# A change to a kernel

A Trainium2 kernel in raw Bass. Each change is traced through the code before it is run; then its result is given, and at the end why.

## The inputs

The reference program's inputs, by name, type and shape:

~~~text
r_item_emb_d128: float32 [2048, 128]
r_item_id: int32 [2048]
r_likes_level: int32 [2048]
r_views_level: int32 [2048]
r_item_seq: int32 [2048, 50]
L0_rec_item_table: float32 [91718, 128]
L0_rec_cate_table: float32 [11, 128]
L0_rec_mm_w: float32 [128, 128]
L0_rec_mm_b: float32 [128]
L0_rec_mm_ln_g: float32 [128]
L0_rec_mm_ln_b: float32 [128]
L0_rec_aw1: float32 [512, 64]
L0_rec_ab1: float32 [64]
L0_rec_aw2: float32 [64, 1]
L0_rec_ab2: float32 [1]
L0_rec_se_w1: float32 [5, 2]
L0_rec_se_b1: float32 [2]
L0_rec_se_w2: float32 [2, 5]
L0_rec_se_b2: float32 [5]
L0_rec_bil_W: float32 [4, 128, 128]
L0_rec_cross_K: float32 [2, 1920, 1920]
L0_rec_cross_bias: float32 [2, 1920]
L0_rec_w1: float32 [1920, 512]
L0_rec_b1: float32 [512]
L0_rec_ln1g: float32 [512]
L0_rec_ln1b: float32 [512]
L0_rec_w2: float32 [512, 256]
L0_rec_b2: float32 [256]
L0_rec_ln2g: float32 [256]
L0_rec_ln2b: float32 [256]
L0_rec_w3: float32 [256, 1]
L0_rec_b3: float32 [1]
~~~

## The kernel

This version passes the check below. Parts that the changes do not touch are left out, as marked.

~~~python
from contextlib import ExitStack
import concourse.bass as bass
from concourse import mybir
ALU = mybir.AluOpType
ACT = mybir.ActivationFunctionType
AX = mybir.AxisListType
F32 = mybir.dt.float32
F32R = mybir.dt.float32r
I32 = mybir.dt.int32
P = 128
EMB = 128
SEQ = 50
HID = 64
FIELDS = 5
FEATS = FIELDS + FIELDS * (FIELDS - 1) // 2
TILES = (4, 4, 4, 4)
CHUNKS = len(TILES)
BASE = tuple(sum(TILES[:c]) for c in range(CHUNKS))
TPC = max(TILES)
NB = TPC * P
GRP = 10
SUB = 5
NG = SEQ // GRP
KG = 5
# ... lines 25 to 32 stand in the diff
LEAST = -3.0e38
MASKED = -1.0e9
DMA = 16
ROWS = {}
_at = 0
for _name, _n in (("mm_b", EMB), ("mm_g", EMB), ("mm_lb", EMB), ("ab1", HID), ("aw2", HID), ("b1", H1),
                  ("b2", H2), ("se_w1", 2 * FIELDS), ("se_b1", 2), ("se_w2", 2 * FIELDS), ("se_b2", FIELDS),
                  ("ab2", 1), ("b3", 1)):
    ROWS[_name] = (_at, _at + _n)
    _at += _n
NROWS = _at
IMG_ROWS = ROWS["ab1"][0]
COLS = {}
_at = 0
for _name, _n in (("g1", 4), ("lb1", 4), ("g2", 2), ("lb2", 2), ("w3", 2), ("cb", 2 * FEATS), ("ab1t", 1), ("aw2h", 2)):
    COLS[_name] = (_at, _at + _n)
    _at += _n
NCOLS = _at
BLOCKS = 2 * FEATS * UNITS
STREAM = BLOCKS + FEATS
STEPS = 2 * FEATS
GROUP_STEPS = {
    4: [[1 + 6 * j + g for g in range(NG)] for j in range(4)],
    3: [[1 + 8 * j + g + g // 3 for g in range(NG)] for j in range(3)],
    2: [[1 + 12 * j + 2 * g for g in range(NG)] for j in range(2)],
}
class Step:
    def __init__(self, chunk, k):
        self.chunk, self.k = chunk, k
        self.layer, self.n = (None, None) if chunk is None else divmod(k, FEATS)
# ... lines 63 to 65 left out
        self.fc = TILES[chunk - 1] if chunk else 0
def make_plan():
    lead = 3
    open_steps = lead + NG * TILES[0] + 5
# ... lines 70 to 73 left out
    for j in range(TILES[0]):
        where.append([lead + NG * j + g for g in range(NG)])
    for c in range(1, CHUNKS):
        at = open_steps + STEPS * (c - 1)
        where += [[at + k for k in ks] for ks in GROUP_STEPS[TILES[c]]]
    for t, ks in enumerate(where):
# ... lines 80 to 85 left out
        if t >= SBUFS:
            assert max(s - 5, 0) > where[t - SBUFS][-1] + 4
    return plan[:open_steps], [plan[open_steps + STEPS * c:open_steps + STEPS * (c + 1)] for c in range(CHUNKS)]
LOADS = ((0, 8), (8, FEATS))
SPLITS = {4: (0, 1), 5: (2, 3), 6: (4,), 7: (5,), 8: (6,), 9: (7,), 10: (8, 9), 11: (10,), 12: (11,), 13: (12,), 14: (13,)}
def link(eng, sem, ins):
    ins.then_inc(sem, 1)
    eng.wait_ge(sem, 1).then_inc(sem, -1)
def build(nc, idx_d, table_d, cate_d, embT_d, rows_d, cols_d, mmw_d, aw1_d, bil_d, kx_d, w1_d, w2_d, out_d, ntiles):
    assert sum(TILES) == ntiles
    with ExitStack() as ctx:
        def sb(name, shape, dt=F32):
            return ctx.enter_context(nc.sbuf_tensor(name, shape, dt))
        def ps(name, shape):
            return ctx.enter_context(nc.psum_tensor(name, shape, F32))
        def sem(name):
            return ctx.enter_context(nc.semaphore(name))
        dnn_d = nc.dram_tensor("dnn_scratch", (ntiles, P, FEATS, P), F32, kind="Internal").ap()
        img_d = nc.dram_tensor("img_scratch", (ntiles, P, EMB), F32, kind="Internal").ap()
        xps = ps("xps", [P, BANKS + 1, 512])
        FCB = BANKS
        mps = xps[:, FCB, :]
        aps = ps("aps", [P, 2 * 512])
        tps = aps[:, 0:SUB * P]
        gps = aps[:, SUB * P:(SUB + 1) * P]
# ... lines 111 to 129 stand in the diff
        hidT = sb("hidT", [P, SUB * P])
        idx_all = sb("idx_all", [P, ntiles, SEQ + 3], I32)
        S = sb("S", [P, SBUFS, FIELDS, EMB])
        tT = sb("tT", [P, 2, P])
        negT = sb("negT", [P, 2, P])
        keep = sb("keep", [P, 2, SEQ])
        mbias = sb("mbias", [P, 2, SEQ])
        sc = sb("sc", [P, NG, GRP])
        pw = sb("pw", [P, GRP])
        nmax = sb("nmax", [P, NG])
        corr = sb("corr", [P, NG])
        gsum = sb("gsum", [P, NG])
        rsum = sb("rsum", [P, NG])
        tiny = sb("tiny", [P, 35])
        cb = tiny[:, 0:2]
        avec = tiny[:, 2:3]
        aconst = tiny[:, 3:4]
        gmax = tiny[:, 4:5]
        rinv = tiny[:, 6:7]
        eps = tiny[:, 8:9]
        se2 = tiny[:, 17:19]
        z5 = tiny[:, 19:24]
        g5 = tiny[:, 24:29]
        fstats = tiny[:, 29:35]
        acc = sb("acc", [P, 2, EMB])
        hist = sb("hist", [P, EMB])
        tgt = sb("tgt", [P, EMB])
        fmv = sb("fmv", [P, TPC, 2])
        fsd = sb("fsd", [P, TPC])
        frstd = sb("frstd", [P, TPC])
        se10 = sb("se10", [P, 2 * FIELDS])
        dn = sb("dn", [P, TPC * H1 // P, P])
        h1 = dn[:].rearrange("p f b -> p (f b)").rearrange("p (t n) -> p t n", t=TPC)
        def h1_T(j):
            return h1[:, j, :].rearrange("p (k b) -> p k b", b=P)
        def h2(j):
            return h1[:, j, 0:H2]
        def pairs(T):
            return [range(2 * q, min(2 * q + 2, T)) for q in range((T + 1) // 2)]
        def g2T(js, k):
            return h1[:, js[0]:js[-1] + 1, H2 + k * P:H2 + (k + 1) * P]
        logits = sb("logits", [P, ntiles])
        probs = sb("probs", [P, ntiles])
        ident = sb("ident", [P, P])
        rows = sb("rows", [P, NROWS - IMG_ROWS])
        cols = sb("cols", [P, NCOLS])
        A3 = sb("A3", [P, HID])
        A02 = sb("A02", [P, 2 * HID])
# ... lines 178 to 184 stand in the diff
        img_mv = eT[:, 1, 6 * ntiles:8 * ntiles].rearrange("p (t s) -> p t s", s=2)
        img_sd = eT[:, 1, 8 * ntiles:9 * ntiles]
        def row(name):
            a, b = ROWS[name]
            return rows[:, a - IMG_ROWS:b - IMG_ROWS]
        def col(name, k, n=1):
            a, _ = COLS[name]
            return cols[:, a + k:a + k + n]
        consts_in = sem("consts_in")
        late_in = sem("late_in")
        consts_ok = sem("consts_ok")
        ident_ok = sem("ident_ok")
        ident_z = sem("ident_z")
        idx_in = sem("idx_in")
        img_in = sem("img_in")
        img_mm = sem("img_mm")
        img_var = sem("img_var")
        img_sd_ready = sem("img_sd_ready")
        img_norm = sem("img_norm")
        img_gelu = sem("img_gelu")
        img_stored = sem("img_stored")
        img_landed = [sem(f"img_landed{i}") for i in range(SBUFS)]
        act_done = sem("act_done")
        dve_done = sem("dve_done")
        raw_landed = [sem(f"raw_landed{i}") for i in range(WRING)]
# ... lines 210 to 213 left out
        hi_done = sem("hi_done")
        w_ready = sem("w_ready")
        x_ready = sem("x_ready")
# ... lines 217 to 220 left out
        xhi_done = sem("xhi_done")
# ... lines 222 to 237 left out
        scaled = sem("scaled")
# ... lines 239 to 250 left out
        se_ready = sem("se_ready")
        seT_ready = sem("seT_ready")
        dn_full = sem("dn_full")
        h1n_ready = sem("h1n_ready")
        fT_ready = sem("fT_ready")
        g_ready = sem("g_ready")
        fmm_ready = sem("fmm_ready")
        h2n_ready = sem("h2n_ready")
        logits_ready = sem("logits_ready")
        lexp_ready = sem("lexp_ready")
        probs_ready = sem("probs_ready")
        probsT_ready = sem("probsT_ready")
        res_ready = sem("res_ready")
        out_stored = sem("out_stored")
        NCONST = 4
        opening, chunks = make_plan()
        TOTAL = CHUNKS * STREAM
        def width(w):
            return KG * P if w % STREAM < BLOCKS else H1
        def raw_slot(w):
            return w % WRING
        def split_slot(w):
            return w % RING
        def span(c):
# ... lines 275 to 280 stand in the diff
        @block.sync
        def _(sp):
            sp.dma_start(idx_all[:], idx_d).then_inc(idx_in, DMA)
            sp.dma_start(dn[:].rearrange("p f b -> p (f b)"), embT_d).then_inc(img_in, DMA)
            sp.dma_start(mmw, mmw_d).then_inc(img_in, DMA)
            sp.dma_start(img_rows.rearrange("p q n -> p (q n)"), rows_d[:, 0:IMG_ROWS]).then_inc(img_in, DMA)
            sp.dma_start(rows[:], rows_d[:, IMG_ROWS:NROWS]).then_inc(consts_in, DMA)
            sp.dma_start(cols[:], cols_d).then_inc(consts_in, DMA)
            sp.dma_start(aw1, aw1_d.rearrange("(q p) n -> p q n", p=P)).then_inc(consts_in, DMA)
            sp.dma_start(bil[:], bil_d.rearrange("i d e -> d i e")).then_inc(late_in, DMA)
            sp.dma_start(w2[:], w2_d.rearrange("(k p) n -> p k n", p=P)).then_inc(late_in, DMA)
            for w in range(TOTAL):
                if w >= WRING:
                    sp.wait_ge(w_free, 1).then_inc(w_free, -1)
                b = w % STREAM
                src = kx_d[b] if b < BLOCKS else w1_d[(b - BLOCKS) * P:(b - BLOCKS + 1) * P, :]
                sp.dma_start(raw[:, raw_slot(w), 0:width(w)], src).then_inc(raw_landed[raw_slot(w)], DMA)
            sp.wait_ge(res_ready, 1).then_inc(res_ready, -1)
            sp.dma_start(out_d, tgt[0:ntiles, :]).then_inc(out_stored, DMA)
            sp.wait_ge(out_stored, DMA)
        @block.gpsimd
        def _(pool):
            nc.gpsimd.memset(ident[:], 0.0).then_inc(ident_z, 1)
            pool.wait_ge(ident_z, 1).then_inc(ident_z, -1)
# ... lines 305 to 328 left out
        def _(pe):
            mm = nc.tensor.matmul
            def images():
                pe.wait_ge(img_in, 3 * DMA)
                for t in range(ntiles):
                    last = mm(xps[:, t // 4, (t % 4) * P:(t % 4 + 1) * P], dn[:, t, :], mmw, start=True, stop=True)
# ... lines 335 to 349 left out
            def hidden():
                pe.wait_ge(te_ready, 1).then_inc(te_ready, -1)
                for a, b in ((0, 512), (512, SUB * P)):
                    if a:
                        pe.wait_ge(hscore_free, 1).then_inc(hscore_free, -1)
                    for u in range(2):
                        last = mm(hsum[u * HID:(u + 1) * HID, a:b], A12[:], eT[:, u, a:b], start=True, stop=False)
                    if b == SUB * P:
                        last.then_inc(eT_free, 2)
                    for u in range(2):
                        last = mm(hsum[u * HID:(u + 1) * HID, a:b], A3[:], teT[:, u, a:b], start=False, stop=True)
                last.then_inc(h_ready, 1)
            def score():
                pe.wait_ge(hid_ready, 1).then_inc(hid_ready, -1)
                for s in range(SUB):
                    last = mm(hscore[:, 2 * s:2 * s + 2], hidT[:, s * P:(s + 1) * P], col("aw2h", 0, 2), start=True, stop=True)
# ... lines 366 to 384 left out
            def products(c, layer, n, kg):
                Xh, Xl = (X0h, X0l) if layer == 0 else (X1h, X1l)
                T = TILES[c]
                out = by_tile(xps[:, n % BANKS, :], c)
                if kg == 0:
                    pe.wait_ge(bank_free, 1).then_inc(bank_free, -1)
                w = c * STREAM + (layer * FEATS + n) * UNITS + kg
                low = raw_slot(w)
                pe.wait_ge(w_ready, 1).then_inc(w_ready, -1)
                for i in range(KG):
                    k = kg * KG + i
                    if n == 0:
                        pe.wait_ge(x_ready, 1).then_inc(x_ready, -1)
                    wh, wl = Wh[:, split_slot(w), i * P:(i + 1) * P], Wl[:, low, i * P:(i + 1) * P]
                    m0 = mm(out, wh, Xh[:, 0:T, k, :], start=(k == 0), stop=False)
                    m1 = mm(out, wh, Xl[:, 0:T, k, :], start=False, stop=False)
                    m2 = mm(out, wl, Xh[:, 0:T, k, :], start=False, stop=(k == FEATS - 1))
                    if i == 0:
                        m0.then_inc(split_free, 1)
                        if c and layer == 0 and n == 0 and kg == 0:
# ... lines 405 to 409 left out
            def w1_products(c):
                T = TILES[c]
                assert T > 1
                tiles = [b for b in (0, 1, 3, 2) if b < T]
                for k in range(FEATS):
                    pe.wait_ge(w_ready, 1).then_inc(w_ready, -1)
                    pe.wait_ge(x_ready, 1).then_inc(x_ready, -1)
                    w = c * STREAM + BLOCKS + k
                    s, low = split_slot(w), raw_slot(w)
                    for b in tiles:
                        if k == 0 and b < BANKS:
# ... lines 421 to 423 left out
                        out = xps[:, b, :]
                        xh, xl = X0h[:, b, k, :], X0l[:, b, k, :]
# ... lines 426 to 437 left out
                for b in range(T, BANKS):
                    pe.wait_ge(bank_free, 1).then_inc(bank_free, -1)
            def fc_turn1(j, bank=FCB):
# ... lines 441 to 443 left out
                for k in range(H1 // P):
                    last = nc.tensor.transpose(xps[:, bank, k * P:(k + 1) * P], h1[:, j, k * P:(k + 1) * P], ident[:])
                last.then_inc(fT_ready, 1)
            def fc_w2(j, bank=FCB):
# ... lines 448 to 450 left out
                for k in range(H1 // P):
                    last = mm(xps[:, bank, 0:H2], h1_T(j)[:, k, :], w2[:, k, :], start=(k == 0), stop=(k == H1 // P - 1))
                last.then_inc(fmm_ready, 1)
            def fc_turn2(js, bank=FCB):
# ... lines 455 to 457 left out
                for k in range(H2 // P):
                    for i, j in enumerate(js):
                        at = (len(js) * k + i) * P
                        last = nc.tensor.transpose(xps[:, bank, at:at + P], h2(j)[:, k * P:(k + 1) * P], ident[:])
                last.then_inc(fT_ready, 1)
            def fc_w3(T):
                pe.wait_ge(g_ready, len(pairs(T))).then_inc(g_ready, -len(pairs(T)))
                pe.wait_ge(bank4_free, 1).then_inc(bank4_free, -1)
                for j in range(T):
                    for k in range(H2 // P):
                        last = mm(mps[:, j:j + 1], g2T([j], k)[:, 0, :], col("w3", k), start=(k == 0),
# ... lines 469 to 486 left out
            def step(p):
                T, k = p.fc, p.k
                products(p.chunk, p.layer, p.n, 0)
# ... lines 490 to 503 left out
                products(p.chunk, p.layer, p.n, 1)
# ... lines 505 to 508 left out
                products(p.chunk, p.layer, p.n, 2)
# ... lines 510 to 528 left out
            T = TILES[-1]
# ... lines 530 to 539 left out
            nc.tensor.transpose(xps[0:ntiles, FCB, 0:P], probs[:, :], ident[:]).then_inc(probsT_ready, 1)
        @block.scalar
        def _(act):
            af = nc.scalar.activation
            def done(ins):
                link(act, act_done, ins)
            def images():
                act.wait_ge(img_var, 1).then_inc(img_var, -1)
                af(img_sd, img_mv[:, :, 1], ACT.Sqrt, bias=eps[:]).then_inc(img_sd_ready, 1)
                act.wait_ge(img_norm, 1).then_inc(img_norm, -1)
                flat = dn[:].rearrange("p t n -> p (t n)")
                af(flat, flat, ACT.Gelu).then_inc(img_gelu, 1)
# ... lines 552 to 557 left out
            def copy_eT(u, swing=None):
                act.wait_ge(tp_ready, 1).then_inc(tp_ready, -1)
                act.wait_ge(eT_free, 1).then_inc(eT_free, -1)
                if swing is not None:
                    done(af(tT[:, swing % 2, :], gps, ACT.Copy))
                    act.sem_inc(tT_ready, 1)
                done(af(eT[:, u, :], tps, ACT.Copy))
                act.sem_inc(tp_free, 1)
                act.sem_inc(eT_ready, 1)
            def copy_tT(t):
                act.wait_ge(tp_ready, 1).then_inc(tp_ready, -1)
                done(af(tT[:, t % 2, :], gps, ACT.Copy))
                act.sem_inc(tp_free, 1)
                act.sem_inc(tT_ready, 1)
            def exps(g):
                act.wait_ge(sc_ready, 1).then_inc(sc_ready, -1)
                if g:
                    af(corr[:, g:g + 1], nmax[:, g - 1:g], ACT.Exp, scale=-1.0, bias=nmax[:, g:g + 1])
                done(af(pw[:], sc[:, g, :], ACT.Exp, bias=nmax[:, g:g + 1], accum_out=gsum[:, g:g + 1]))
                act.sem_inc(p_ready, 1)
            def weigh(g):
                for s in range(GRP):
                    x = e[:, g * GRP + s, :]
                    last = af(x, x, ACT.Copy, scale=pw[:, s:s + 1])
                last.then_inc(weighed, 1)
            def tail_gate():
                act.wait_ge(gate_ready, 1).then_inc(gate_ready, -1)
                af(g5[:], g5[:], ACT.Exp, scale=-1.0).then_inc(gexp_ready, 1)
            def tail_copy(t):
                if 0 < t <= TILES[0]:
                    act.wait_ge(dn_free, 1).then_inc(dn_free, -1)
                elif t:
                    act.wait_ge(dnn_stored, DMA * (t - TILES[0]))
                act.wait_ge(tp_ready, 1).then_inc(tp_ready, -1)
                done(af(dn[:, 0:FIELDS, :].rearrange("p s b -> p (s b)"), tps, ACT.Copy))
                act.sem_inc(tp_free, 1)
                act.sem_inc(S_free, 1)
                act.sem_inc(seT_ready, 1)
            def tail_store(t):
                act.wait_ge(dn_full, 1).then_inc(dn_full, -1)
                act.dma_start(dnn_d[t], dn[:, 0:FEATS, :]).then_inc(dnn_stored, DMA)
            def tail_hi(j):
                act.wait_ge(dn_full, 1).then_inc(dn_full, -1)
                af(X0h[:, j, :, :], dn[:, 0:FEATS, :], ACT.Copy).then_inc(hi_done, 1)
# ... lines 602 to 615 stand in the diff
                    if k == a:
# ... lines 617 to 627 stand in the diff
            def fc_gelu1(j, bank=FCB):
                act.wait_ge(fT_ready, 1).then_inc(fT_ready, -1)
                for k in range(H1 // P):
                    last = af(h1_T(j)[:, k, :], xps[:, bank, k * P:(k + 1) * P], ACT.Gelu, scale=col("g1", k), bias=col("lb1", k))
                done(last)
                if bank == FCB:
                    act.sem_inc(bank4_free, 1)
                act.sem_inc(g_ready, 1)
            def fc_gelu2(js, bank=FCB):
                act.wait_ge(fT_ready, 1).then_inc(fT_ready, -1)
                n = len(js)
                for k in range(H2 // P):
                    last = af(g2T(js, k), xps[:, bank, n * k * P:n * (k + 1) * P].rearrange("p (t b) -> p t b", t=n),
                              ACT.Gelu, scale=col("g2", k), bias=col("lb2", k))
                done(last)
                if bank == FCB:
# ... lines 644 to 651 stand in the diff
                if p.summed:
                    exps(p.summed[1])
                    weigh(p.summed[1])
                if p.gate is not None:
                    tail_gate()
                if p.lift is not None:
                    tail_copy(p.lift)
                if p.grp:
                    copy_eT(0)
                    copy_eT(1, p.swing)
                elif p.swing is not None:
                    copy_tT(p.swing)
                if p.pair is not None:
                    tail_hi(p.pair)
            def step(p):
                c, k, T = p.chunk, p.k, p.fc
                if c and k == 0:
                    r_hi(c, FEATS - 1)
                unit(c, 3 * k)
                if p.fetch is not None:
                    head_fetch(p.fetch)
                if p.summed:
                    exps(p.summed[1])
                    weigh(p.summed[1])
                if p.n or p.layer:
                    x_hi(*((c, p.layer, p.n - 1) if p.n else (c, 0, FEATS - 1)))
# ... lines 678 to 690 left out
                if p.pair is not None:
                    tail_store(p.pair)
                if p.grp:
                    copy_eT(1, p.swing)
                elif p.swing is not None:
                    copy_tT(p.swing)
                unit(c, 3 * k + 2)
                if T and k in (1, T + 2):
                    fc_sd(T)
            def w1_stage(c):
                for k in range(FEATS):
                    unit(c, BLOCKS + k)
                    if k == 0:
                        x_hi(c, 1, FEATS - 1)
                    if c + 1 < CHUNKS:
                        if k == 0:
                            rows_load(c + 1)
                        for r in SPLITS.get(k, ()):
                            r_hi(c + 1, r)
            act.sem_inc(S_free, SBUFS)
            act.sem_inc(tp_free, 1)
            act.sem_inc(eT_free, 2)
            act.wait_ge(consts_ok, 1).then_inc(consts_ok, -1)
            images()
# ... lines 715 to 722 stand in the diff
                w1_stage(c)
            T = TILES[-1]
            fc_sd(T)
            for j in range(T):
                fc_gelu1(j, j)
            fc_sd(T)
            for q, js in enumerate(pairs(T)):
                fc_gelu2(js, q)
            act.wait_ge(logits_ready, 1).then_inc(logits_ready, -1)
            af(probs[:], logits[:], ACT.Exp, scale=-1.0).then_inc(lexp_ready, 1)
        @block.vector
        def _(dve):
            v = nc.vector
            def done(ins):
                link(dve, dve_done, ins)
            def images():
                dve.wait_ge(img_mm, 1).then_inc(img_mm, -1)
                psum = xps[:].rearrange("p k n -> p (k n)").rearrange("p (t n) -> p t n", n=EMB)
                def wide(q):
                    return img_rows[:, q:q + 1, :].to_broadcast([P, ntiles, EMB])
                done(v.tensor_tensor(dn[:], psum, wide(0), ALU.add))
                for t in range(ntiles):
                    last = v.bn_stats(img_stats[:, t, :], dn[:, t, :])
                done(last)
# ... lines 747 to 751 left out
                for t in range(ntiles):
                    last = v.tensor_scalar(dn[:, t, :], dn[:, t, :], img_mv[:, t, 0:1], img_sd[:, t:t + 1],
                                           ALU.subtract, ALU.mult)
                done(last)
                done(v.tensor_tensor(dn[:], dn[:], wide(1), ALU.mult))
                v.tensor_tensor(dn[:], dn[:], wide(2), ALU.add).then_inc(img_norm, 1)
            def head_aim(t):
# ... lines 759 to 761 left out
                done(v.tensor_tensor(tgt[:], S[:, b, 2, :], S[:, b, 3, :], ALU.add))
                dve.sem_inc(tgt_ready, 1)
                done(v.tensor_scalar(keep[:, par, :], idx_all[:, t, 0:SEQ], 0.0, None, ALU.not_equal))
                done(v.tensor_scalar(mbias[:, par, :], idx_all[:, t, 0:SEQ], 0.0, MASKED, ALU.is_equal, ALU.mult))
            def head_neg(t):
                par = t % 2
                dve.wait_ge(m_ready, 1).then_inc(m_ready, -1)
                done(v.tensor_scalar(negT[:, par, :], mps[:, P:2 * P], col("ab1t", 0), -1.0, ALU.add, ALU.mult))
                done(v.tensor_scalar(cb[:, par:par + 1], mps[:, 2 * P:2 * P + 1], aconst[:], None, ALU.add))
                dve.sem_inc(bank4_free, 1)
            def times_target(t):
                par = t % 2
                dve.wait_ge(eT_ready, 2).then_inc(eT_ready, -2)
                v.tensor_tensor(teT[:].rearrange("p u (s b) -> p (u s) b", b=P), eT[:].rearrange("p u (s b) -> p (u s) b", b=P),
                                tT[:, par:par + 1, :].to_broadcast([P, GRP, P]), ALU.mult).then_inc(te_ready, 1)
# ... lines 777 to 781 left out
            def softmax_max(t, g):
# ... lines 783 to 785 left out
                done(v.scalar_tensor_tensor(out=sc[:, g, :], in0=hscore, scalar=cb[:, par:par + 1], in1=keep[:, par, k],
                                            op0=ALU.add, op1=ALU.mult))
                dve.sem_inc(hscore_free, 1)
                done(v.tensor_tensor(sc[:, g, :], sc[:, g, :], mbias[:, par, k], ALU.add))
                done(v.tensor_reduce(gmax[:], sc[:, g, :], AX.X, ALU.max))
                before = nmax[:, g - 1:g] if g else -LEAST
                v.tensor_scalar(nmax[:, g:g + 1], gmax[:], -1.0, before, ALU.mult, ALU.min).then_inc(sc_ready, 1)
            def softmax_sum(g):
# ... lines 794 to 796 left out
                else:
                    done(v.scalar_tensor_tensor(out=rsum[:, g:g + 1], in0=rsum[:, g - 1:g], scalar=corr[:, g:g + 1],
                                                in1=gsum[:, g:g + 1], op0=ALU.mult, op1=ALU.add))
                if g == NG - 1:
                    done(v.reciprocal(rinv[:], rsum[:, g:g + 1]))
            def history(t, g):
# ... lines 803 to 806 left out
                done(v.tensor_reduce(hist[:] if g else acc[:, par, :], x, AX.X, ALU.add))
                dve.sem_inc(e_free, 1)
                if g:
                    done(v.scalar_tensor_tensor(out=acc[:, par, :], in0=acc[:, par, :], scalar=corr[:, g:g + 1],
                                                in1=hist[:], op0=ALU.mult, op1=ALU.add))
            def tail_fold(t):
                b = t % SBUFS
                done(v.tensor_scalar(S[:, b, 4, :], acc[:, t % 2, :], rinv[:], None, ALU.mult))
                done(v.tensor_reduce(z5[:], S[:, b, :, :], AX.X, ALU.add))
                w1v = row("se_w1").rearrange("p (j f) -> p j f", j=2)
                done(v.scalar_tensor_tensor(out=se10[:].rearrange("p (j f) -> p j f", j=2),
                                            in0=z5[:].rearrange("p (o f) -> p o f", o=1).to_broadcast([P, 2, FIELDS]),
                                            scalar=1.0 / EMB, in1=w1v, op0=ALU.mult, op1=ALU.mult))
                done(v.tensor_reduce(se2[:], se10[:].rearrange("p (j f) -> p j f", j=2), AX.X, ALU.add))
                done(v.tensor_tensor(se2[:], se2[:], row("se_b1"), ALU.add))
                done(v.tensor_scalar(se2[:], se2[:], 0.0, None, ALU.max))
                w2v = row("se_w2").rearrange("p (f j) -> p f j", j=2)
                done(v.tensor_tensor(se10[:].rearrange("p (f j) -> p f j", j=2),
                                     se2[:].rearrange("p (o j) -> p o j", o=1).to_broadcast([P, FIELDS, 2]), w2v, ALU.mult))
                done(v.tensor_reduce(g5[:], se10[:].rearrange("p (f j) -> p f j", j=2), AX.X, ALU.add))
                done(v.tensor_tensor(g5[:], g5[:], row("se_b2"), ALU.add))
                dve.sem_inc(gate_ready, 1)
            def tail_gate_apply(t):
                b = t % SBUFS
                dve.wait_ge(gexp_ready, 1).then_inc(gexp_ready, -1)
                done(v.tensor_scalar(g5[:], g5[:], 1.0, None, ALU.add))
                done(v.reciprocal(g5[:], g5[:]))
                done(v.tensor_tensor(S[:, b, :, :], S[:, b, :, :],
                                     g5[:].rearrange("p (f o) -> p f o", o=1).to_broadcast([P, FIELDS, EMB]), ALU.mult))
                dve.sem_inc(se_ready, 1)
            def tail_pairs():
                dve.wait_ge(m_ready, 1).then_inc(m_ready, -1)
                at = FIELDS
                for i in range(4):
                    n = FIELDS - 1 - i
                    v.tensor_tensor(dn[:, at:at + n, :], dn[:, i + 1:FIELDS, :],
                                    mps[:, i * P:(i + 1) * P].rearrange("p (o b) -> p o b", o=1).to_broadcast([P, n, P]),
                                    ALU.mult).then_inc(dve_done, 1)
                    at += n
                dve.wait_ge(dve_done, 4).then_inc(dve_done, -4)
                dve.sem_inc(bank4_free, 1)
                dve.sem_inc(dn_full, 1)
            def tail_lo(j):
                dve.wait_ge(hi_done, 1).then_inc(hi_done, -1)
                hi = X0h[:, j, :, :].bitcast(F32)
                done(v.tensor_tensor(X0l[:, j, :, :], dn[:, 0:FEATS, :], hi, ALU.subtract))
                dve.sem_inc(dn_free, 1)
            def w_lo(w):
                rs, slot, n = raw_slot(w), split_slot(w), width(w)
                dve.wait_ge(hi_done, 1).then_inc(hi_done, -1)
                v.tensor_tensor(Wl[:, rs, 0:n], raw[:, rs, 0:n], Wh[:, slot, 0:n].bitcast(F32),
                                ALU.subtract).then_inc(lo_done, 1)
            def w_out():
                dve.wait_ge(lo_done, 1).then_inc(lo_done, -1)
                dve.sem_inc(w_ready, 1)
# ... lines 862 to 886 stand in the diff
            def x_lo(c, layer, n):
# ... lines 888 to 899 stand in the diff
                done(v.bn_aggr(fmv[:, j, :], fstats[:]))
            def fc_rstd(T):
                dve.wait_ge(fsd_ready, 1).then_inc(fsd_ready, -1)
                done(v.reciprocal(frstd[:, 0:T], fsd[:, 0:T]))
            def fc_norm(j, x):
                return v.tensor_scalar(x, x, fmv[:, j, 0:1], frstd[:, j:j + 1], ALU.subtract, ALU.mult)
            def fc_norms1(T):
                fc_rstd(T)
                for j in range(T):
                    fc_norm(j, h1[:, j, :]).then_inc(h1n_ready, 1)
            def fc_bias2(j, bank=FCB):
                dve.wait_ge(fmm_ready, 1).then_inc(fmm_ready, -1)
                done(v.tensor_tensor(h2(j), xps[:, bank, 0:H2], row("b2"), ALU.add))
                if bank == FCB:
                    dve.sem_inc(bank4_free, 1)
            def fc_norms2(T):
                fc_rstd(T)
                for js in pairs(T):
                    if len(js) > 1:
                        done(fc_norm(js[0], h2(js[0])))
                    fc_norm(js[-1], h2(js[-1])).then_inc(h2n_ready, 1)
            def fc_logits(c):
                dve.wait_ge(fmm_ready, 1).then_inc(fmm_ready, -1)
                done(v.tensor_scalar(logits[:, BASE[c]:BASE[c] + TILES[c]], mps[:, 0:TILES[c]], row("b3"), None, ALU.add))
                dve.sem_inc(bank4_free, 1)
            def h1_bias(b):
                done(v.tensor_tensor(h1[:, b, :], xps[:, b, :], row("b1"), ALU.add))
                dve.sem_inc(bank_free if b < BANKS else bank4_free, 1)
            def h1_rest(c):
                dve.wait_ge(mm_done, 1).then_inc(mm_done, -1)
                for b in range(1, TILES[c]):
                    h1_bias(b)
                if TILES[c] < BANKS:
                    dve.sem_inc(bank_free, BANKS - TILES[c])
            def opening_step(p):
                if p.neg is not None:
                    head_neg(p.neg)
                if p.summed:
                    softmax_max(*p.summed)
                if p.open:
                    hidden_max(p.open[0])
                if p.summed:
                    history(*p.summed)
                if p.pair is not None:
                    tail_pairs()
                if p.grp:
                    times_target(p.grp[0])
                if p.gate is not None:
                    tail_gate_apply(p.gate)
                if p.fold is not None:
                    tail_fold(p.fold)
                if p.aim is not None:
                    head_aim(p.aim)
                if p.pair is not None:
                    tail_lo(p.pair)
            def step(p):
                c, k, T = p.chunk, p.k, p.fc
                prev = (c, p.layer, p.n - 1) if p.n else (c, 0, FEATS - 1) if p.layer else None
# ... lines 958 to 964 stand in the diff
                    h1_rest(c - 1)
                unit(c, 3 * k)
                if prev:
                    x_scale(*prev)
                unit_out(c, 3 * k)
                if T and 3 <= k < T + 3:
                    fc_bias2(k - 3)
                if p.neg is not None:
                    head_neg(p.neg)
                if prev:
                    x_end(*prev)
                if T and k == T + 2:
                    fc_stats(T - 1, h2(T - 1))
                    dve.sem_inc(fvar_ready, 1)
                if p.open:
                    hidden_max(p.open[0])
                if p.summed:
                    history(*p.summed)
                unit(c, 3 * k + 1)
                if prev:
                    x_lo(*prev)
                unit_out(c, 3 * k + 1)
                if T and k == T + 5:
                    fc_logits(c - 1)
                if p.pair is not None:
                    tail_pairs()
                if p.grp:
                    times_target(p.grp[0])
                unit(c, 3 * k + 2)
                unit_out(c, 3 * k + 2)
                if p.gate is not None:
                    tail_gate_apply(p.gate)
                if p.fold is not None:
                    tail_fold(p.fold)
                if p.aim is not None:
                    head_aim(p.aim)
                if T and k == 0:
                    for j in range(T):
                        fc_stats(j, h1[:, j, :])
                    dve.sem_inc(fvar_ready, 1)
                if T and k == 1:
                    fc_norms1(T)
                if T and 3 <= k < T + 2:
                    fc_stats(k - 3, h2(k - 3))
                if T and k == T + 2:
                    fc_norms2(T)
# ... lines 1011 to 1017 stand in the diff
                        dve.wait_ge(mm_done, 1).then_inc(mm_done, -1)
                        h1_bias(0)
                    unit(c, BLOCKS + k)
                    unit_out(c, BLOCKS + k)
                    if k == 0:
                        x_lo(c, 1, FEATS - 1)
                    if c + 1 < CHUNKS:
                        for r in SPLITS.get(k, ()):
                            r_lo(c + 1, r)
            dve.sem_inc(bank_free, BANKS)
            dve.sem_inc(bank4_free, 1)
            dve.sem_inc(hscore_free, 1)
            done(v.memset(eps[:], EPS))
# ... lines 1031 to 1037 stand in the diff
            done(v.tensor_reduce(aconst[:], part, AX.X, ALU.add))
            done(v.tensor_tensor(aconst[:], aconst[:], row("ab2"), ALU.add))
            done(v.tensor_copy(A3[:], aw1[:, 3, :]))
            done(v.tensor_tensor(A12[:], aw1[:, 1, :], aw1[:, 2, :], ALU.subtract))
            done(v.tensor_scalar(col("cb", 0, FEATS), col("cb", 0, FEATS), 1.0, None, ALU.add))
            dve.sem_inc(consts_ok, 2)
            dve.wait_ge(idx_in, DMA)
            images()
# ... lines 1046 to 1052 stand in the diff
            for c in range(CHUNKS):
                for p in chunks[c]:
                    step(p)
                w1_stage(c)
            c, T = CHUNKS - 1, TILES[-1]
            fc_stats(0, h1[:, 0, :])
            dve.wait_ge(mm_done, 1).then_inc(mm_done, -1)
            for j in range(1, T):
                h1_bias(j)
                fc_stats(j, h1[:, j, :])
            if T < BANKS:
                dve.sem_inc(bank_free, BANKS - T)
            dve.sem_inc(fvar_ready, 1)
            fc_norms1(T)
            for j in range(T):
                fc_bias2(j, j)
                fc_stats(j, h2(j))
            dve.sem_inc(fvar_ready, 1)
            fc_norms2(T)
            fc_logits(c)
            dve.sem_inc(logits_ready, 1)
            dve.wait_ge(lexp_ready, 1).then_inc(lexp_ready, -1)
            done(v.tensor_scalar(probs[:], probs[:], 1.0, None, ALU.add))
            done(v.reciprocal(probs[:], probs[:]))
            dve.sem_inc(probs_ready, 1)
            dve.wait_ge(probsT_ready, 1).then_inc(probsT_ready, -1)
            done(v.tensor_copy(tgt[0:ntiles, :], xps[0:ntiles, FCB, 0:P]))
            dve.sem_inc(res_ready, 1)
def kernel(**inputs):
    import numpy as np
    import concourse.bacc as bacc
    from concourse.bass_utils import run_bass_kernel_spmd as run
    x = {k.removeprefix("L0_rec_"): np.asarray(a) for k, a in inputs.items()}
    batch = x["r_item_seq"].shape[0]
    tiles = batch // P
    def column(name):
        return x[name].reshape(-1, 1)
    idx = np.concatenate([x["r_item_seq"], column("r_item_id"), column("r_likes_level"), column("r_views_level")], axis=1)
    rows = {"mm_b": x["mm_b"], "mm_g": x["mm_ln_g"], "mm_lb": x["mm_ln_b"], "ab1": x["ab1"], "aw2": x["aw2"], "b1": x["b1"],
            "b2": x["b2"], "se_w1": x["se_w1"].T, "se_b1": x["se_b1"], "se_w2": x["se_w2"].T, "se_b2": x["se_b2"],
            "ab2": x["ab2"], "b3": x["b3"]}
    blank = np.zeros(HID, np.float32)
    cols = {"g1": x["ln1g"], "lb1": x["ln1b"], "g2": x["ln2g"], "lb2": x["ln2b"], "w3": x["w3"], "cb": x["cross_bias"],
            "ab1t": np.tile(x["ab1"], 2), "aw2h": np.concatenate([x["aw2"].reshape(-1), blank, blank, x["aw2"].reshape(-1)])}
    host = {
        "idx": idx.reshape(tiles, P, SEQ + 3).transpose(1, 0, 2),
        "item_table": x["item_table"],
        "cate_table": x["cate_table"],
        "embT": x["r_item_emb_d128"].T,
        "rows": np.broadcast_to(np.concatenate([rows[k].reshape(-1) for k in ROWS]), (P, NROWS)),
        "cols": np.concatenate([cols[k].reshape(-1, P).T for k in COLS], axis=1),
        "mm_w": x["mm_w"],
        "aw1": x["aw1"],
        "bil_W": x["bil_W"],
        "cross_K": x["cross_K"].reshape(2, UNITS, KG, P, FEATS, P).transpose(0, 4, 1, 3, 2, 5)
                   .reshape(2 * FEATS * UNITS, P, KG * P),
# ... lines 1109 to 1115 stand in the diff
        arrays[f"in_{name}"] = a
        args.append(nc.dram_tensor(f"in_{name}", a.shape, mybir.dt.from_np(a.dtype), kind="ExternalInput").ap())
    out = nc.dram_tensor("out_probs", (tiles, P), F32, kind="ExternalOutput").ap()
    build(nc, *args, out, tiles)
    r = run(nc, [arrays], core_ids=[0])
    return r.results[0]["out_probs"].reshape(batch)
~~~

## The check

Each version is built for the chip and then run in the instruction-level simulator with its race detector on. The run must end, and the outputs must be finite and agree with the reference within bounds. A version can fail by a data race, a semaphore race, a deadlock, NaN or inf, wrong values, a read of memory that it has not written, or a refusal by the build. The simulator fills memory that was never written with NaN and refuses most reads of bytes that still belong to an earlier tile.

## Change 1, to the kernel above

~~~diff
--- before.py
+++ after.py
@@ -25,8 +25,9 @@
 UNITS = FEATS // KG
 H1 = 512
 H2 = 256
-RING = 3
-WRING = 5
+RING = 4
+WRING = 6
+LOOK = RING - 1
 SBUFS = 3
 BANKS = 3
 EPS = 1e-5
@@ -111,19 +112,19 @@
         hps = ps("hps", [P, 2 * 512])
         hsum = hps[:, 0:SUB * P]
         hscore = hps[:, SUB * P:SUB * P + GRP]
-        xraw_at = -(-nc.sbuf_base // 32) * 32
-        xraw = sb("xraw", [P, TPC, FEATS, P])
-        assert nc.sbuf_base == xraw_at + 4 * TPC * FEATS * P
-        X1l = nc.alloc_sbuf_tensor_at("X1l", [P, TPC, FEATS, P], F32R, offset=xraw_at)
+        x_at = -(-nc.sbuf_base // 32) * 32
+        x1f = sb("x1f", [P, TPC, FEATS, P])
+        x0f = sb("x0f", [P, TPC, FEATS, P])
+        assert nc.sbuf_base == x_at + 8 * TPC * FEATS * P
+        X1l = nc.alloc_sbuf_tensor_at("X1l", [P, TPC, FEATS, P], F32R, offset=x_at)
+        X0l = nc.alloc_sbuf_tensor_at("X0l", [P, TPC, FEATS, P], F32R, offset=x_at + 4 * TPC * FEATS * P)
         X0h = sb("X0h", [P, TPC, FEATS, P], F32R)
-        X0l = sb("X0l", [P, TPC, FEATS, P], F32R)
         X1h = sb("X1h", [P, TPC, FEATS, P], F32R)
         raw_at = -(-nc.sbuf_base // 32) * 32
         raw = sb("raw", [P, WRING, KG * P])
         assert nc.sbuf_base == raw_at + 4 * WRING * KG * P
         Wl = nc.alloc_sbuf_tensor_at("Wl", [P, WRING, KG * P], F32R, offset=raw_at)
         Wh = sb("Wh", [P, RING, KG * P], F32R)
-        xnew = sb("xnew", [P, NB])
         e = sb("e", [P, NG * GRP, EMB])
         eT = sb("eT", [P, 2, SUB * P])
         teT = sb("teT", [P, 2, SUB * P])
@@ -178,7 +179,7 @@
         A12 = sb("A12", [P, HID])
         bil = sb("bil", [P, 4, EMB])
         w2 = sb("w2", [P, H1 // P, H2])
-        aw1 = xnew[:, 0:4 * HID].rearrange("p (q n) -> p q n", q=4)
+        aw1 = x1f[:, 0, 0:2, :].rearrange("p f b -> p (f b)").rearrange("p (q n) -> p q n", q=4)
         img_rows = eT[:, 0, 0:IMG_ROWS].rearrange("p (q n) -> p q n", q=3)
         mmw = eT[:, 0, IMG_ROWS:IMG_ROWS + EMB]
         img_stats = eT[:, 1, 0:6 * ntiles].rearrange("p (t s) -> p t s", s=6)
@@ -275,6 +276,8 @@
             return TILES[c] * P
         def by_tile(x, c):
             return x.rearrange("p (t b) -> p t b", b=P)[:, 0:TILES[c], :]
+        def fresh(c, layer, n):
+            return (x1f, x0f)[layer][:, 0:TILES[c], n, :]
         def e_sub(g, u, s):
             return e[:, g * GRP + 2 * s + u, :]
         block = ctx.enter_context(nc.Block())
@@ -602,14 +605,14 @@
             def w_hi(w):
                 rs, n = raw_slot(w), width(w)
                 act.wait_ge(raw_landed[rs], DMA).then_inc(raw_landed[rs], -DMA)
-                if w > 1:
+                if w >= LOOK:
                     act.wait_ge(split_free, 1).then_inc(split_free, -1)
                 af(Wh[:, split_slot(w), 0:n], raw[:, rs, 0:n], ACT.Copy).then_inc(hi_done, 1)
             def rows_load(c):
                 act.wait_ge(x1_free, 1).then_inc(x1_free, -1)
                 act.wait_ge(dnn_stored, DMA * (BASE[c] + TILES[c] - TILES[0]))
                 for i, (a, b) in enumerate(LOADS):
-                    act.dma_start(xraw[:, 0:TILES[c], a:b, :],
+                    act.dma_start(x1f[:, 0:TILES[c], a:b, :],
                                   dnn_d[BASE[c]:BASE[c] + TILES[c], :, a:b, :].rearrange("t p f b -> p t f b")).then_inc(rows_landed[i], DMA)
             def r_hi(c, k):
                 for i, (a, _) in enumerate(LOADS):
@@ -617,11 +620,11 @@
                         act.wait_ge(rows_landed[i], c * DMA)
                 act.wait_ge(x0_free, 1).then_inc(x0_free, -1)
                 T = TILES[c]
-                af(X0h[:, 0:T, k, :], xraw[:, 0:T, k, :], ACT.Copy).then_inc(hi_done, 1)
+                af(X0h[:, 0:T, k, :], x1f[:, 0:T, k, :], ACT.Copy).then_inc(hi_done, 1)
             def x_hi(c, layer, n):
                 act.wait_ge(xnew_ready, 1).then_inc(xnew_ready, -1)
                 Xh = X1h if layer == 0 else X0h
-                af(Xh[:, 0:TILES[c], n, :], by_tile(xnew[:], c), ACT.Copy).then_inc(xhi_done, 1)
+                af(Xh[:, 0:TILES[c], n, :], fresh(c, layer, n), ACT.Copy).then_inc(xhi_done, 1)
             def fc_sd(T):
                 act.wait_ge(fvar_ready, 1).then_inc(fvar_ready, -1)
                 af(fsd[:, 0:T], fmv[:, 0:T, 1], ACT.Sqrt, bias=eps[:]).then_inc(fsd_ready, 1)
@@ -644,8 +647,8 @@
                     act.sem_inc(bank4_free, 1)
                 act.sem_inc(g_ready, 1)
             def unit(c, b):
-                if c * STREAM + b + 2 < TOTAL:
-                    w_hi(c * STREAM + b + 2)
+                if c * STREAM + b + LOOK < TOTAL:
+                    w_hi(c * STREAM + b + LOOK)
             def opening_step(p):
                 if p.fetch is not None:
                     head_fetch(p.fetch)
@@ -715,8 +718,8 @@
             for p in opening:
                 opening_step(p)
                 if p.k == 6:
-                    w_hi(0)
-                    w_hi(1)
+                    for w in range(LOOK):
+                        w_hi(w)
             for c in range(CHUNKS):
                 for p in chunks[c]:
                     step(p)
@@ -862,25 +865,24 @@
             def r_lo(c, k):
                 T = TILES[c]
                 dve.wait_ge(hi_done, 1).then_inc(hi_done, -1)
-                v.tensor_tensor(X0l[:, 0:T, k, :], xraw[:, 0:T, k, :], X0h[:, 0:T, k, :].bitcast(F32),
+                v.tensor_tensor(X0l[:, 0:T, k, :], x1f[:, 0:T, k, :], X0h[:, 0:T, k, :].bitcast(F32),
                                 ALU.subtract).then_inc(x_ready, 1)
-            def x_sum(c, n):
+            def x_sum(c, layer, n):
                 T = TILES[c]
-                v.tensor_tensor(by_tile(xnew[:], c), X0h[:, 0:T, n, :].bitcast(F32), X0l[:, 0:T, n, :].bitcast(F32),
+                v.tensor_tensor(fresh(c, layer, n), X0h[:, 0:T, n, :].bitcast(F32), x0f[:, 0:T, n, :],
                                 ALU.add).then_inc(sum_done, 1)
             def x_scale(c, layer, n):
-                nb = span(c)
                 dve.wait_ge(sum_done, 1).then_inc(sum_done, -1)
                 dve.wait_ge(mm_done, 1).then_inc(mm_done, -1)
-                v.scalar_tensor_tensor(out=xnew[:, 0:nb], in0=xps[:, n % BANKS, 0:nb], scalar=col("cb", layer * FEATS + n),
-                                       in1=xnew[:, 0:nb], op0=ALU.add, op1=ALU.mult).then_inc(scaled, 1)
+                v.scalar_tensor_tensor(out=fresh(c, layer, n), in0=by_tile(xps[:, n % BANKS, :], c), scalar=col("cb", layer * FEATS + n),
+                                       in1=fresh(c, layer, n), op0=ALU.add, op1=ALU.mult).then_inc(scaled, 1)
             def x_end(c, layer, n):
-                T, xn = TILES[c], by_tile(xnew[:], c)
+                T, xn = TILES[c], fresh(c, layer, n)
                 dve.wait_ge(scaled, 1).then_inc(scaled, -1)
                 dve.sem_inc(bank_free, 1)
                 if layer == 1:
                     done(v.tensor_tensor(xn, xn, X1h[:, 0:T, n, :].bitcast(F32), ALU.add))
-                    done(v.tensor_tensor(xn, xn, X1l[:, 0:T, n, :].bitcast(F32), ALU.add))
+                    done(v.tensor_tensor(xn, xn, x1f[:, 0:T, n, :], ALU.add))
                 dve.sem_inc(xnew_ready, 1)
                 if layer == 1 and n == FEATS - 1 and c + 1 < CHUNKS:
                     dve.sem_inc(x1_free, 1)
@@ -888,12 +890,12 @@
                 T = TILES[c]
                 Xh, Xl = (X1h, X1l) if layer == 0 else (X0h, X0l)
                 dve.wait_ge(xhi_done, 1).then_inc(xhi_done, -1)
-                v.tensor_tensor(Xl[:, 0:T, n, :], by_tile(xnew[:], c), Xh[:, 0:T, n, :].bitcast(F32), ALU.subtract).then_inc(x_ready, 1)
+                v.tensor_tensor(Xl[:, 0:T, n, :], fresh(c, layer, n), Xh[:, 0:T, n, :].bitcast(F32), ALU.subtract).then_inc(x_ready, 1)
             def unit(c, b):
-                if c * STREAM + b + 2 < TOTAL:
-                    w_lo(c * STREAM + b + 2)
+                if c * STREAM + b + LOOK < TOTAL:
+                    w_lo(c * STREAM + b + LOOK)
             def unit_out(c, b):
-                if c * STREAM + b + 2 < TOTAL:
+                if c * STREAM + b + LOOK < TOTAL:
                     w_out()
             def fc_stats(j, x):
                 done(v.bn_stats(fstats[:], x))
@@ -958,7 +960,7 @@
                 if c and k == 0:
                     r_lo(c, FEATS - 1)
                 if prev:
-                    x_sum(c, prev[2])
+                    x_sum(*prev)
                 if p.summed:
                     softmax_max(*p.summed)
                 if T and k == 0:
@@ -1011,7 +1013,7 @@
             def w1_stage(c):
                 for k in range(FEATS):
                     if k == 0:
-                        x_sum(c, FEATS - 1)
+                        x_sum(c, 1, FEATS - 1)
                         x_scale(c, 1, FEATS - 1)
                         x_end(c, 1, FEATS - 1)
                     if k == FEATS - 1:
@@ -1031,7 +1033,7 @@
             dve.wait_ge(consts_in, (NCONST - 1) * DMA)
             done(v.tensor_tensor(A02[:, 0:HID], aw1[:, 0, :], aw1[:, 2, :], ALU.add))
             done(v.tensor_copy(A02[:, HID:2 * HID], A02[:, 0:HID]))
-            part = xnew[:, 4 * HID:5 * HID]
+            part = x1f[:, 0, 2, 0:HID]
             done(v.tensor_tensor(part, A02[:, 0:HID], row("aw2"), ALU.mult))
             done(v.tensor_reduce(avec[:], part, AX.X, ALU.add))
             done(v.tensor_tensor(part, row("ab1"), row("aw2"), ALU.mult))
@@ -1046,7 +1048,7 @@
             for p in opening:
                 opening_step(p)
                 if p.k == 6:
-                    for w in range(2):
+                    for w in range(LOOK):
                         w_lo(w)
                         w_out()
             dve.sem_inc(x_ready, FEATS)
@@ -1109,7 +1111,7 @@
         "w1": x["w1"],
         "w2": x["w2"],
     }
-    nc = bacc.Bacc("TRN2", target_bir_lowering=False, num_devices=1, dynamic_dma_scratch_size=8192)
+    nc = bacc.Bacc("TRN2", target_bir_lowering=False, num_devices=1, dynamic_dma_scratch_size=4096)
     arrays, args = {}, []
     for name, a in host.items():
         a = np.ascontiguousarray(a)
~~~

### Trace

1. The hunks in order.
- Constants: RING 3→4, WRING 5→6, new LOOK = 3.
- SBUF: `xraw` becomes `x1f` (under `X1l`). `X0l` becomes an alias of the new `x0f`. `xnew` goes.
- `aw1` moves to `x1f[:, 0, 0:2, :]`.
- `fresh(c, layer, n)` is new: x1f row n for layer 0, x0f row n for layer 1.
- ACT: `w_hi` waits split_free from w = 3. `rows_load`, `r_hi` and `x_hi` use the new names. `unit` looks 3 ahead. The opening does three `w_hi`.
- DVE: `r_lo` reads `x1f`; `x_sum`, `x_scale`, `x_end` and `x_lo` work on `fresh`. `unit` and `unit_out` look 3 ahead. Both `x_sum` callers change. `part` moves to `x1f[:, 0, 2, 0:HID]`. The opening does three `w_lo`/`w_out`.
- Builder: the DMA scratch goes from 8192 to 4096.

2. Does it fit? FEATS = 15, so each X buffer is 4·15·128·4 = 30720 B.
- x1f, x0f, X0h, X1h: 122880. raw 6·2560 = 15360. Wh 4·2560 = 10240. Sum 148480.
- e 25600, eT and teT 10240, hidT 2560: 186880.
- idx_all 3392, S 7680, tT and negT 2048, keep and mbias 800: 200800.
- sc, pw and the four small ones 320, tiny 140, acc/hist/tgt 2048, fmv/fsd/frstd 64, se10 40: 203412.
- dn 8192, logits and probs 128, ident 512, rows 925·4 = 3700, cols 47·4 = 188: 216132.
- A3/A02/A12 1024, bil 2048, w2 4096: 223300.

The Trainium skill's SBUF page gives 224 KiB = 229376 B active per partition. With 4096 of scratch that leaves 1980 B before padding. The old total was 220228 + 8192 = 228420, the new one 227396, so this is 1024 B less than what already fitted. Space closes.

3. Do the aliases land right? `x_at` is rounded up to 32, and 30720 is a multiple of 32, so x0f starts at x_at + 30720. That equals X0l's `offset=x_at + 4 * TPC * FEATS * P`. The assert wants x_at + 8·7680 = x_at + 61440, which is two buffers.

4. Split ring. Is slot w%4 free when `w_hi(w)` writes it? PE does `m0.then_inc(split_free, 1)` on a unit's first matmul. `w_hi(3)` takes increment 1 (unit 0 started), and `w_hi(w)` takes that of unit w−3. Matmuls complete in program order (Trainium skill, TensorE page), so unit w−4, last owner of slot w%4, has finished.
- w = 4: unit 1 started, so unit 0 and slot 0 are done.
- w = 105: unit 102 started, 101 done, slot 1.
- Last, w = 419: slot 3, previous owner 415; unit 416 started.

The increment inside `w1_products` is in left-out lines. The guard `< TOTAL` is the same on ACT and DVE, so 3 increments are left over instead of 2, and nothing printed waits on them.

5. Raw ring. `sp.wait_ge(w_free, 1)` before load w ≥ 6 takes the release of unit w−6, which also owned Wl slot w%6. The increment of w_free stands in left-out lines. Could this block? `w_hi(w+3)` needs load w+3, which needs the release of unit w−3. By step 4 unit w has started, so unit w−3 is complete. The old code needed the same unit: w+2−5 = w−3. `raw_landed` follows WRING and gets one more semaphore.

6. Does looking further ahead close a cycle? `w_hi(w+LOOK)` waits for the start of unit w, as it did with distance 2. Unit w needs w_ready number w+1. The opening posts w = 0, 1, 2, and `unit_out` for w−3 posts w. At w = 0, PE needs w_ready (posted), x_ready (`sem_inc(x_ready, FEATS)`) and bank_free (3). At w = 45, the start of layer 1, m0 needs only row 0's x_ready, from `x_lo(0,0,0)` at step 1. No new edge.

7. `hi_done` is shared by `w_hi`, `r_hi` and `tail_hi`, all on ACT. The opening places three `w_hi` after `opening_step` k = 6, and DVE places three `w_lo` at the same point. In the steps both do row 14, then the unit. The increments come from one engine and meet waits in the same order.

8. `aw1`: 2·128 = 256 floats = 4·64, contiguous within the row, so the rearrange holds. SP's DMA writes it, and DVE waits `consts_in` for 3·16 before reading. `part` uses feature row 2, disjoint from rows 0 and 1. The first later write is `x_sum(0,0,0)` at chunk 0 step 1, on DVE, behind the `done` links of the readers. No stale or unwritten read.

9. Layer 0, `x_sum(c, 0, n)` writes x1f row n earlier than the old `x_lo` did. Does it destroy chunk c's loaded rows before they are split? `r_hi`/`r_lo` for rows 0 to 13 sit in the previous `w1_stage` (SPLITS), and row 14 at step k = 0. The first `x_sum` comes at step 1. ACT's reads are ordered by `hi_done`, which `r_lo` waits on; DVE's own come earlier, with `w_out`'s wait for a later `lo_done` in between. Row 14 is overwritten only at step 15. Did PE finish the old X1l? `rows_load(c)` already waited for x1_free behind the last mm_done. Closed.

10. Layer 1, `x_sum(c, 1, n)` rewrites x0f row n, the bytes of X0l, in place. Can PE still be reading X0l? Layer 0's last product, n = 14, runs at step 14. `x_scale(c,0,14)` at step 15 executes `dve.wait_ge(mm_done, 1)` for it. The first `x_sum(c,1,0)` is at step 16, and layer 1 products use X1h and X1l. So PE is finished. Is x0[n] needed again? Only by row n's own `x_scale`, which now reads the sum in the same place.
- n = 0, step 16: sum, scale, add X1h[0] and x1f[0], `x_hi` to X0h[0], `x_lo` to X0l[0].
- n = 7, step 23: the same on row 7.
- n = 14, w1_stage k = 0: the same, then x_ready.

`w1_products` takes x_ready per k before X0l row k.

11. In-place hazards. `x_lo` writes Xl over its own in0; ACT's read of those bytes is behind `xhi_done`. `x_scale` waits sum_done, `x_end` waits scaled, and both adds are `done`. The second add reads `x1f` row n, the bytes `x_lo(c,0,n)` wrote as X1l fifteen steps before. The values are (Kx+b)·x0 + x1, unchanged.

12. Reuse between chunks. `x_end(c,1,14)` reads x1f row 14, is `done`, then increments x1_free. ACT loads chunk c+1 into x1f. Chunk c's last fresh row is in x0f row 14, so the load does not touch it. `r_lo(c+1, r)` writes X0l row r after `x0_free`; row 14 comes only at step 0 of the next chunk. Closed.

13. Operands. `x_scale` has a [P,4,128] PSUM in0 against SBUF [P,4,128] with tile stride 1920 elements; partitions come from dim 0, with one PSUM tensor input, which VectorE allows. `x_sum` reads X0h by bitcast and x0f as plain F32. X0l and X1l are still written through their F32R names, so matmul producers are unchanged. No printed line still names `xraw` or `xnew`.

14. The halved scratch holds descriptors for GpSimd's gathers, and those lines are left out. The Trainium skill warns that too many descriptors for the carveout hang a kernel. The size of one gather cannot be read from what is printed, so this stays an open risk and not a finding.

15. Weighing. No printed line gives a fault. The riskiest new access is the in-place `x_sum` on x0f in layer 1, closed by the mm_done wait in `x_scale(c,0,14)` one step earlier. The remaining doubt is the 4096-byte scratch. The forecast is a pass.

Verdict before the run: it passes the check (chance of passing: 86 in 100).

### Result

The version read memory that it had not written, or went out of bounds.

~~~text
RuntimeError: Attempt to read data for sbuf tensor x0f (id: 7) accessed memory that's potentially conflicting with
  - X0l_50 (line 120, 
~~~

## Trying a fix

The message, cut after "line 120,", says that a read named x0f (id 7) meets bytes held by X0l. Line 120 of the changed file allocates X0l over x0f. In chunk 0, `tail_lo` writes its rows as X0l; no printed line has written x0f when `x_sum(0,0,0)` first reads `x0f[:, 0:T, n, :]`. The change replaced `X0l[...].bitcast(F32)` there. Sharing bytes does not share the right to read: this read must use the name of the last writer. `x_end` has the same slip: layer 0's `x_lo` writes X1l, but its second add now reads x1f. Both reads need their old F32R names and bitcasts. The reads through `fresh` follow `x_sum`'s or `x_scale`'s write of that name, so mending the two source operands keeps the new layout.

~~~diff
--- before.py
+++ after.py
@@ -870,5 +870,5 @@
             def x_sum(c, layer, n):
                 T = TILES[c]
-                v.tensor_tensor(fresh(c, layer, n), X0h[:, 0:T, n, :].bitcast(F32), x0f[:, 0:T, n, :],
+                v.tensor_tensor(fresh(c, layer, n), X0h[:, 0:T, n, :].bitcast(F32), X0l[:, 0:T, n, :].bitcast(F32),
                                 ALU.add).then_inc(sum_done, 1)
             def x_scale(c, layer, n):
@@ -883,5 +883,5 @@
                 if layer == 1:
                     done(v.tensor_tensor(xn, xn, X1h[:, 0:T, n, :].bitcast(F32), ALU.add))
-                    done(v.tensor_tensor(xn, xn, x1f[:, 0:T, n, :], ALU.add))
+                    done(v.tensor_tensor(xn, xn, X1l[:, 0:T, n, :].bitcast(F32), ALU.add))
                 dve.sem_inc(xnew_ready, 1)
                 if layer == 1 and n == FEATS - 1 and c + 1 < CHUNKS:
~~~

Each source now carries its last writer's name, and every later read through `fresh` follows a write of that name. Layer 1's `x_sum` reads X0l and writes x0f on the same bytes, as `w_lo` already does with raw and Wl. No space, count or wait changes. The remaining risks are ownership of rows interleaved between two names, which must be tracked by bytes, and the 4096-byte scratch that the first fault may have hidden. A pass is likely. Chance of passing: 85 in 100.

The patched version passed the check.

The pass confirms that reading the two sources as `X0l` and `X1l` satisfies the check, and that the 4096-byte scratch and the rows interleaved between two names do not fail it in the simulator. The patch only quiets the check: bytes, values and order are the same as before. It gives up no overlap and no part of the change. Neither hunk was run alone, and the patched version was not run on a chip.

## Why change 1 failed

For most reads, this simulator wants bytes read under the name that last wrote them. The rule comes from the simulator's refusal, read with the stated check. Before the change the same two reads went through `X0l` and `X1l` with a bitcast, the names under which `tail_lo`, `r_lo` and `x_lo` write.

The message names only the read of `x0f`; that the read of `x1f` in `x_end` would be refused too is inferred from the same rule. By the code, only the checker objects: `tail_lo` is closed by `done` before the sum, and both reads stand in the same place in the order as in the kernel before the change, which passed. No chip run shows it.

The trace in hindsight. Step 13 went wrong. It noted that "`x_sum` reads X0h by bitcast and x0f as plain F32" and that `X0l` is written through its F32R name, but used the two facts only for operand legality. Step 11 even stated that the second add reads `x1f` row n, "the bytes `x_lo(c,0,n)` wrote as X1l", and passed it because the values are unchanged. Both steps took a shared address to make two names interchangeable. Step 15's claim that no printed line gives a fault falls with them.

The diff shows the contrast: both removed lines read through a bitcast of the F32R name. The old kernel already aliased `xraw` and `X1l`, yet its printed reads of `xraw` came after a load under `xraw`, and `X0l` was a buffer of its own.

The space total in step 2, the ring counts in steps 4 and 5, and the ordering in steps 9 and 10 hold on recount.

To carry over. When a change lays two named tensors over the same SBUF bytes, list for each read the name under which those bytes were last written. This simulator refuses most reads under the other name even when address, order and values are right.
